# A change to a kernel

A Trainium2 kernel in raw Bass. Each change is traced through the code before it is run; then its result is given, and at the end why.

## The inputs

The reference program's inputs, by name, type and shape:

~~~text
x: float32 [8, 128, 256]
ctx_2048: float32 [8, 128, 256]
L0_xattn_Wi: float32 [768, 16]
L0_xattn_bi: float32 [16]
L0_xattn_Wf: float32 [768, 16]
L0_xattn_bf: float32 [16]
L0_xattn_ln_scale: float32 [256]
L0_ffn_w_gate: float32 [1024, 256]
L0_ffn_w_up: float32 [1024, 256]
L0_ffn_w_down: float32 [256, 1024]
~~~

## The kernel

This version passes the check below. Parts that the changes do not touch are left out, as marked.

~~~python
from contextlib import ExitStack
import numpy as np
import concourse.bass as bass
from concourse import mybir
P = 128
B, S, E, NH = 8, 128, 256, 16
DH = E // NH
I = 1024
NJ = 4
HG = NH // NJ
EC = E // P
IC = I // P
VW = 32
EPS_LN, EPS_M, EPS_Q = 1e-5, 1e-6, 1e-5
# ... lines 15 to 20 stand in the diff
F32 = mybir.dt.float32
BF16 = mybir.dt.bfloat16
def after(eng, sem, count):
# ... lines 24 to 30 stand in the diff
        def sem(name):
            return ctx.enter_context(nc.semaphore(name))
        bank = [ctx.enter_context(nc.psum_tensor(f"bank{i}", [P, 512], F32)) for i in range(4)]
        pair = [ctx.enter_context(nc.psum_tensor(f"pair{i}", [P, 1024], F32)) for i in range(2)]
        bank += [pair[0][:, 0:512], pair[0][:, 512:1024], pair[1][:, 0:512], pair[1][:, 512:1024]]
# ... lines 36 to 51 stand in the diff
        mv = sb("mv", [P, B, 2])
        veps = sb("veps", [P, B])
        rstd = sb("rstd", [P, B])
        qt = sb("qt", [P, EC, B, S])
        logits = sb("logits", [P, 2, HG, B, NJ])
        fabs = sb("fabs", [P, S])
# ... lines 58 to 64 left out
        mrow = sb("mrow", [P, S])
        parts = sb("parts", [P, 3, 2, S], BF16)
        rest = sb("rest", [P, 2, 2, S])
        enm = sb("enm", [P, HG, B, NJ])
        vsum = sb("vsum", [P, B * NH])
        vaug = sb("vaug", [P, B * NH, VW])
        glhs = sb("glhs", [15, B * NJ, S], BF16)
# ... lines 72 to 77 stand in the diff
        hout = sb("hout", [P, 2, NH, DH])
# ... lines 79 to 84 stand in the diff
        veps2 = sb("veps2", [P, 2])
        rstd2 = sb("rstd2", [P, 2])
        y = sb("y", [P, 2, E])
# ... lines 88 to 94 stand in the diff
        wsum = sb("wsum", [P, 3])
        wmean = sb("wmean", [P, 3])
        wthr = sb("wthr", [P, 2, 3])
        gsc = sb("gsc", [P, B])
        usc = sb("usc", [P, B])
        xqt = sb("xqt", [P, B, EC, P], BF16)
        sg = wf[0].rearrange("p (u n) -> p u n", u=2)
        hqi = wf[1][:, 0:512].bitcast(BF16)
        hqt = wf[1][:, 512:1024].bitcast(BF16)
        inter = qt[:, 0, :, :].rearrange("p b s -> p (b s)")
        bf1 = cmat[:, 0:2, :].rearrange("p a n -> p (a n)")
        bf2 = cmat[:, 2:4, :].rearrange("p a n -> p (a n)")
        it = dt_[:, 0:2, :].rearrange("p a n -> p (a n)")
# ... lines 108 to 115 stand in the diff
        zero_ok = sem("zero_ok")
        identb_ok = sem("identb_ok")
        indb_ok = sem("indb_ok")
        wkv_ok = sem("wkv_ok")
# ... lines 120 to 122 left out
        rstd_ok = sem("rstd_ok")
        xn_ok = sem("xn_ok")
# ... lines 125 to 130 stand in the diff
        fexp_ok = sem("fexp_ok")
# ... lines 132 to 134 left out
        mrowt_ok = sem("mrowt_ok")
# ... lines 136 to 138 left out
        parts_out = sem("parts_out")
        rows_in = sem("rows_in")
        vsum_ok = sem("vsum_ok")
        vaug_ok = sem("vaug_ok")
        wabs_ok = sem("wabs_ok")
        wtot_ok = sem("wtot_ok")
        wmean_ok = sem("wmean_ok")
        wthr_ok = sem("wthr_ok")
# ... lines 147 to 149 left out
        expo_ok = sem("expo_ok")
        exp_ok = sem("exp_ok")
        mask_ok = sem("mask_ok")
        qk_ok = sem("qk_ok")
        c_ok = sem("c_ok")
# ... lines 155 to 167 left out
        hout_ok = sem("hout_ok")
        hln_ok = sem("hln_ok")
        x1_ok = sem("x1_ok")
# ... lines 171 to 177 left out
        yrec_ok = sem("yrec_ok")
# ... lines 179 to 186 stand in the diff
        inter_ok = sem("inter_ok")
        bf1_ok = sem("bf1_ok")
        bf2_ok = sem("bf2_ok")
        itp_ok = sem("itp_ok")
        it_ok = sem("it_ok")
        had_ok = sem("had_ok")
# ... lines 193 to 195 left out
        hk_ok = sem("hk_ok")
        hq_ok = sem("hq_ok")
        hqi_ok = sem("hqi_ok")
# ... lines 199 to 206 left out
        qk_bank = bank[0:4]
        expo_bank = bank[4:6]
# ... lines 209 to 222 stand in the diff
            sp.wait_ge(indb_ok, 1)
            for h in range(HG):
# ... lines 225 to 242 stand in the diff
            for u in range(2):
# ... lines 244 to 283 stand in the diff
                nc.scalar.copy(hts[:, :], pvt[:, :]).then_inc(hts_ok, 1)
            def square(b):
# ... lines 286 to 332 stand in the diff
            nc.gpsimd.memset(mhalf[:, :], -0.5).then_inc(pool_const, 1)
            for n in range(2):
                sl = slice(4 * n, 4 * n + 4)
# ... lines 336 to 339 left out
                pool.wait_ge(pool_const, 2)
                nc.gpsimd.tensor_tensor(rstd[:, sl], veps[:, sl], mhalf[:, 0:4], ALU.pow).then_inc(rstd_ok, 1)
            nc.gpsimd.memset(glhs[:, :, :], 1.0).then_inc(pool_const, 1)
            nc.gpsimd.memset(vaug[:, :, DH:VW], 0.0).then_inc(zero_ok, 1)
            pool.wait_ge(zero_ok, 1)
            nc.gpsimd.memset(vaug[:, :, DH:DH + 1], 1.0).then_inc(pool_const, 1)
            pool.wait_ge(vsum_ok, 2)
            nc.gpsimd.tensor_tensor(vaug[:, :, 0:DH], v[:, :, :],
# ... lines 348 to 355 stand in the diff
                u = b % 2
# ... lines 357 to 362 stand in the diff
                nc.gpsimd.tensor_tensor(small[:, u, 6, sl], small[:, u, 5, sl], mhalf[:, sl], ALU.pow
                                        ).then_inc(hrs_ok, 1)
                if half == 1:
# ... lines 366 to 419 stand in the diff
                for c in range(EC):
# ... lines 421 to 452 stand in the diff
                after(pe, hts_ok, b)
                for h in range(HG):
                    last = nc.tensor.matmul(pvt[VW * h:VW * h + VW, S * j:S * j + S],
                                            vaug[:, NH * b + HG * j + h, :], cmat[:, j, S * h:S * h + S],
                                            start=True, stop=True)
                last.then_inc(pv_ok, 1)
# ... lines 459 to 484 stand in the diff
                    after(pe, hqt_ok, b - 1)
                else:
                    after(pe, outb_ok, b - 1)
                for k in range(4 * half, 4 * half + 4):
                    last = nc.tensor.transpose(tr2[:, P * k:P * k + P], bf2[:, P * k:P * k + P], ident[:, :])
                last.then_inc(itp_ok, 1)
# ... lines 491 to 497 stand in the diff
                for hf in range(2):
                    for c in range(EC):
                        last = nc.tensor.matmul(banks[hf][:, :], xqt[:, b, c, :],
                                                wq[n][:, I * c + 512 * hf:I * c + 512 * hf + 512],
                                                start=(c == 0), stop=(c == EC - 1))
                last.then_inc(gate_ok if n == 0 else up_ok, 1)
            def hadamard(b):
                pe.wait_ge(it_ok, 2 * (b + 1))
# ... lines 506 to 510 left out
                last.then_inc(had_ok, 1)
            def ints_transposed(b):
                pe.wait_ge(hqi_ok, b + 1)
                pe.wait_ge(it_ok, 2 * min(b + 2, B) - (1 if b + 1 < B else 0))
# ... lines 515 to 517 left out
                last.then_inc(hqtp_ok, 1)
            def down(b):
                pe.wait_ge(hqt_ok, b + 1)
                pe.wait_ge(it_ok, 2 * min(b + 2, B))
                for k in range(IC):
                    last = nc.tensor.matmul(tr2[:, 512:512 + E], hqt[:, P * k:P * k + P],
                                            wq[2][:, E * k:E * k + E], start=(k == 0), stop=(k == IC - 1))
                last.then_inc(down_ok, 1)
# ... lines 526 to 545 stand in the diff
        @block.vector
        def _(dve):
            for n in range(2):
# ... lines 549 to 551 left out
                for b in range(4 * n, 4 * n + 4):
# ... lines 553 to 563 stand in the diff
                    chunked = xn[:, b, :].rearrange("p (c j r) -> p j c r", j=NJ, c=EC)
# ... lines 565 to 580 stand in the diff
                                    ).then_inc(gate_step, 1)
# ... lines 582 to 585 left out
            dve.wait_ge(pool_const, 1)
# ... lines 587 to 595 left out
            nc.vector.tensor_scalar(gm[:, 1, :], mrun[:, :], -1.0, None, ALU.mult).then_inc(gate_step, 1)
            nc.vector.tensor_tensor(mrow[:, :], mrun[:, :], fcum[:, :], ALU.add).then_inc(mrow_ok, 1)
            dve.wait_ge(gate_step, 6)
            for n in range(3):
                cur = gm[:, :, :] if n == 0 else rest[:, n - 1, :, :]
                nc.vector.tensor_copy(parts[:, n, :, :], cur).then_inc(parts_ok, 1)
                if n < 2:
                    dve.wait_ge(parts_ok, n + 1)
# ... lines 604 to 616 stand in the diff
                                        ).then_inc(wneg_ok, 1)
                dve.wait_ge(wneg_ok, n + 1)
                nc.vector.scalar_tensor_tensor(out=wq[n][:, :], in0=wf[n][:, :], scalar=wthr[:, 0, n:n + 1],
                                               in1=wneg[:, :], op0=ALU.is_gt, op1=ALU.subtract
# ... lines 621 to 629 stand in the diff
                if b == 0:
                    dve.wait_ge(enm_ok, 1)
                dve.wait_ge(hsq_ok, b + 1)
                after(dve, hfac_ok, b - 1)
# ... lines 634 to 640 left out
                nc.vector.tensor_tensor(sm[:, 0, :], nat[:, :, DH], sm[:, 0, :], ALU.max).then_inc(den_ok, 1)
# ... lines 642 to 646 left out
                nc.vector.tensor_tensor(sm[:, 3, :], sm[:, 1, :], sm[:, 1, :], ALU.mult).then_inc(rden2_ok, 1)
                dve.wait_ge(rden2_ok, b + 1)
                dve.wait_ge(hvar_ok, b + 1)
                nc.vector.tensor_tensor(sm[:, 4, :], sm[:, 3, :], sm[:, 2, :], ALU.mult).then_inc(hvr_ok, 1)
# ... lines 651 to 661 stand in the diff
                nc.vector.bn_stats(stats2[:, u, :], x1[:, b, :]).then_inc(stats2_ok, 1)
                dve.wait_ge(stats2_ok, b + 1)
                nc.vector.bn_aggr(mv2[:, u, :], stats2[:, u, :]).then_inc(mv2_ok, 1)
                dve.wait_ge(mv2_ok, b + 1)
                nc.vector.tensor_scalar(y[:, u, :], x1[:, b, :], mv2[:, u, 0:1], None, ALU.subtract
                                        ).then_inc(y_ok, 1)
                dve.wait_ge(y_ok, b + 1)
                nc.vector.tensor_reduce(tiny[:, u, 0:1], y[:, u, :], AX.X, ALU.max, apply_absolute_value=True
                                        ).then_inc(ymax_ok, 1)
            def quantise_tokens(b):
                u = b % 2
                ti = tiny[:, u, :]
                dve.wait_ge(rstd2_ok, b + 1)
                dve.wait_ge(ymax_ok, b + 1)
                nc.vector.tensor_scalar(ti[:, 1:2], ti[:, 0:1], rstd2[:, u:u + 1], EPS_Q, ALU.mult, ALU.max
# ... lines 677 to 716 stand in the diff
                after(dve, bf1_ok, 2 * b)
                for hf in range(2):
                    last = nc.vector.tensor_tensor(inter[:, 512 * hf:512 * hf + 512], up2[hf][:, :],
                                                   sg[:, b % 2, 512 * hf:512 * hf + 512], ALU.mult)
                last.then_inc(inter_ok, 1)
            def butterflies(b):
                dve.wait_ge(inter_ok, b + 1)
                after(dve, bf2_ok, 2 * b)
                nc.vector.tensor_tensor(bf1[:, 0:512], inter[:, 0:512], inter[:, 512:I], ALU.add
                                        ).then_inc(bf1_ok, 1)
                nc.vector.tensor_tensor(bf1[:, 512:I], inter[:, 0:512], inter[:, 512:I], ALU.subtract
                                        ).then_inc(bf1_ok, 1)
                dve.wait_ge(bf1_ok, 2 * (b + 1))
                after(dve, itp_ok, 2 * b)
                s4 = bf1[:, :].rearrange("p (a m n) -> p m a n", a=2, m=2)
                d4 = bf2[:, :].rearrange("p (a m n) -> p m a n", a=2, m=2)
                nc.vector.tensor_tensor(d4[:, 0, :, :], s4[:, 0, :, :], s4[:, 1, :, :], ALU.add
                                        ).then_inc(bf2_ok, 1)
                nc.vector.tensor_tensor(d4[:, 1, :, :], s4[:, 0, :, :], s4[:, 1, :, :], ALU.subtract
                                        ).then_inc(bf2_ok, 1)
            def hidden_scale(b):
                u = b % 2
                ft = ftiny[:, u, :]
                dve.wait_ge(had_ok, b + 1)
# ... lines 741 to 750 left out
                nc.vector.tensor_scalar(ft[:, 3:4], ft[:, 2:3], usc[:, b:b + 1], QB, ALU.mult, ALU.mult
                                        ).then_inc(hk_ok, 1)
            def hidden_ints(b):
                dve.wait_ge(hq_ok, b + 1)
                after(dve, hqtp_ok, b)
                nc.vector.tensor_scalar(hqi[:, :], hq[:, :], MAGIC, QB - 1, ALU.subtract, ALU.min
                                        ).then_inc(hqi_ok, 1)
            def result(b):
                u = b % 2
                dve.wait_ge(down_ok, b + 1)
                after(dve, out_done[u], 16 * (b // 2))
# ... lines 762 to 769 stand in the diff
                    hidden_scale(i + 1)
# ... lines 771 to 774 left out
def kernel(**inputs):
# ... lines 776 to 778 left out
    rows = np.arange(E).reshape(NJ, EC, 32).transpose(1, 0, 2).reshape(EC, P)
    ctx_n = f["ctx_2048"]
    wif = np.concatenate([f["L0_xattn_Wi"], f["L0_xattn_Wf"]], axis=1).reshape(3, E, 2 * NH)
    i128 = np.arange(P)
    parity = (i128[:, None] & i128[None, :])
    bits = np.zeros_like(parity)
# ... lines 785 to 813 stand in the diff
~~~

## The check

Each version is built for the chip and then run in the instruction-level simulator with its race detector on. The run must end, and the outputs must be finite and agree with the reference within bounds. A version can fail by a data race, a semaphore race, a deadlock, NaN or inf, wrong values, a read of memory that it has not written, or a refusal by the build. The simulator fills memory that was never written with NaN and refuses most reads of bytes that still belong to an earlier tile.

## Change 1, to the kernel above

~~~diff
--- before.py
+++ after.py
@@ -15,6 +15,8 @@
 QB = 128.0
 MAGIC = 12582912.0
 LOWEST = -3.0e38
+FIRST = P + 6 * 2 * NH + 4
+SECOND = 4 * P + E + HG * S
 ALU = mybir.AluOpType
 ACT = mybir.ActivationFunctionType
 AX = mybir.AxisListType
@@ -24,7 +26,7 @@
     if isinstance(count, int) and count <= 0:
         return
     eng.wait_ge(sem, count)
-def build(nc, x_h, ctx_h, ctxt_h, wgate_h, bias_h, ln_h, wg_h, wu_h, wd_h, ident_h, had_h, ind_h, par_h, out_h, scratch):
+def build(nc, x_h, ctx_h, ctxt_h, first_h, second_h, wg_h, wu_h, wd_h, out_h, scratch):
     with ExitStack() as ctx:
         def sb(name, shape, dt=F32):
             return ctx.enter_context(nc.sbuf_tensor(name, shape, dt))
@@ -36,16 +38,18 @@
         x = sb("x", [P, B, E])
         v = sb("v", [P, B * NH, DH])
         ctxt = sb("ctxt", [P, EC, B, S])
-        wgate = sb("wgate", [P, 3 * EC, 2 * NH])
+        first = sb("first", [P, FIRST])
+        second = sb("second", [P, SECOND])
+        ident = first[:, 0:P]
+        wgate = first[:, P:P + 6 * 2 * NH].rearrange("p (c w) -> p c w", c=3 * EC)
+        bias = first[:, FIRST - 4:FIRST - 2]
+        par = first[:, FIRST - 2:FIRST]
+        had = second[:, 0:4 * P]
+        ln = second[:, 4 * P:4 * P + E]
+        ind = second[0:12, 4 * P + E:SECOND]
         wkv = sb("wkv", [P, EC, 2 * NH])
-        bias = sb("bias", [P, 2])
-        ln = sb("ln", [P, E])
-        ident = sb("ident", [P, P])
         identb = sb("identb", [P, P], BF16)
-        had = sb("had", [P, 4 * P])
-        ind = sb("ind", [12, HG * S])
         indb = sb("indb", [12, HG * S], BF16)
-        par = sb("par", [P, 2])
         ones = sb("ones", [P, P])
         mhalf = sb("mhalf", [P, NH])
         stats = sb("stats", [P, B, 6])
@@ -72,6 +76,8 @@
         grhs = sb("grhs", [15, HG, B * NJ, S], BF16)
         kr = sb("kr", [P, 2, 2, EC, S])
         dt_ = sb("dt", [P, NJ, HG * S])
+        dtiles = [dt_[:, j, :] for j in range(NJ)] + [v[:, 32 * j:32 * j + 32, :].rearrange("p h d -> p (h d)")
+                                                      for j in range(NJ)]
         cmat = sb("cmat", [P, NJ, HG * S])
         hsq = sb("hsq", [P, 2, NH, DH])
         small = sb("small", [P, 2, 8, NH])
@@ -79,6 +85,7 @@
         hln = sb("hln", [P, 2, E])
         x1 = sb("x1", [P, B, E])
         xn = x1
+        logit_rows = cmat[0:2 * NH, 0:2, :]
         hts = sb("hts", [P, HG * S])
         stats2 = sb("stats2", [P, 2, 6])
         mv2 = sb("mv2", [P, 2, 2])
@@ -88,7 +95,6 @@
         tiny = sb("tiny", [P, 2, 8])
         yq = sb("yq", [P, 2, E])
         xq = sb("xq", [P, B, E], BF16)
-        stok = sb("stok", [P, B])
         wf = [sb(f"wf{n}", [P, 2048]) for n in range(3)]
         wneg = sb("wneg", [P, 2048], BF16)
         wq = [sb(f"wq{n}", [P, 2048], BF16) for n in range(3)]
@@ -108,8 +114,8 @@
         hq = dt_[:, 2:4, :].rearrange("p a n -> p (a n)")
         ftiny = sb("ftiny", [P, 2, 6])
         outb = sb("outb", [P, 2, E])
-        const_in = sem("const_in")
-        wgate_in = sem("wgate_in")
+        first_in = sem("first_in")
+        second_in = sem("second_in")
         ctxt_in = sem("ctxt_in")
         v_in = sem("v_in")
         pool_const = sem("pool_const")
@@ -125,6 +131,8 @@
         qtp_ok = sem("qtp_ok")
         qt_ok = sem("qt_ok")
         logitp_ok = sem("logitp_ok")
+        logitr_ok = sem("logitr_ok")
+        logitn_ok = sem("logitn_ok")
         logit_ok = sem("logit_ok")
         gatep_ok = sem("gatep_ok")
         fabs_ok = sem("fabs_ok")
@@ -179,8 +187,7 @@
         yk_ok = sem("yk_ok")
         yq_ok = sem("yq_ok")
         xq_ok = sem("xq_ok")
-        xqt_in = sem("xqt_in")
-        tokscale_ok = sem("tokscale_ok")
+        xqt_in = [sem(f"xqt_in{b}") for b in range(B)]
         gate_ok = sem("gate_ok")
         up_ok = sem("up_ok")
         silu_ok = sem("silu_ok")
@@ -209,14 +216,14 @@
         pvt = bank[6]
         nat = bank[7].rearrange("p (h w) -> p h w", w=VW)
         gate2, up2 = bank[0:2], bank[2:4]
-        had2, tr2 = pair[0], pair[1]
+        tr2, had2 = pair[0], pair[1]
         groups = [(b, j) for b in range(B) for j in range(NJ)]
         NG = len(groups)
         @block.sync
         def _(sp):
             for n in range(2):
                 sp.dma_start(x[:, 4 * n:4 * n + 4, :], x_h[:, 4 * n:4 * n + 4, :]).then_inc(x_in[n], 16)
-            sp.dma_start(ctxt[:, :, :, :], ctxt_h).then_inc(ctxt_in, 16)
+            sp.dma_start(second[:, :], second_h).then_inc(second_in, 16)
             sp.dma_start(v[:, :, :], ctx_h).then_inc(v_in, 16)
             for n, w_h in enumerate((wg_h, wu_h, wd_h)):
                 sp.dma_start(wf[n][:, :], w_h).then_inc(wf_in[n], 16)
@@ -225,18 +232,16 @@
                 sp.dma_start(grhs[0:12, h, :, :], indb[:, S * h:S * h + S].rearrange("r (o s) -> r o s", o=1)
                              .to_broadcast([12, B * NJ, S])).then_inc(ind_in, 16)
             sp.wait_ge(parts_ok, 3)
-            for h in range(HG):
-                sp.dma_start(scratch[h].rearrange("n o g t -> g n o t"), parts[32 * h:32 * h + 32, :, :, :]
-                             ).then_inc(parts_out, 16)
-            sp.wait_ge(parts_out, 16 * HG)
+            sp.dma_start(scratch, parts[:, :, :, :]).then_inc(parts_out, 16)
+            sp.wait_ge(parts_out, 16)
             sp.wait_ge(pool_const, 3)
-            sp.dma_start(grhs[12:15, :, :, :].rearrange("n h g s -> n h (g s)"),
-                         scratch[:, :, 1, :, :].rearrange("h n g s -> n h (g s)")).then_inc(rows_in, 16)
-            sp.dma_start(glhs[0:12, :, :].rearrange("r g t -> r (g t)"),
-                         scratch[:, :, 0, :, :].rearrange("h n g t -> (h n) (g t)")).then_inc(rows_in, 16)
+            sp.dma_start(grhs[12:15, :, :, :].rearrange("n h g s -> n (h g) s"),
+                         scratch[:, :, 1, :].rearrange("p n s -> n p s")).then_inc(rows_in, 16)
+            sp.dma_start(glhs[0:4, :, :], scratch[:, 0, 0, :].rearrange("(h g) t -> h g t", h=HG)
+                         ).then_inc(rows_in, 16)
             for b in range(B):
                 sp.wait_ge(xq_ok, b + 1)
-                sp.dma_start_transpose(xqt[:, b, :, :], xq[:, b, :]).then_inc(xqt_in, 16)
+                sp.dma_start_transpose(xqt[:, b, :, :], xq[:, b, :]).then_inc(xqt_in[b], 16)
             for b in range(B):
                 sp.wait_ge(outb_ok, b + 1)
                 sp.dma_start(out_h[:, b, :], outb[:, b % 2, :]).then_inc(out_done[b % 2], 16)
@@ -244,40 +249,47 @@
                 sp.wait_ge(out_done[u], 16 * B // 2)
         @block.scalar
         def _(act):
-            act.dma_start(ident[:, :], ident_h).then_inc(const_in, 16)
-            act.dma_start(wgate[:, :, :], wgate_h).then_inc(wgate_in, 16)
-            for dst, src in ((par[:, :], par_h), (bias[:, :], bias_h), (ind[:, :], ind_h),
-                             (ln[:, :], ln_h.to_broadcast([P, E])), (had[:, :], had_h)):
-                act.dma_start(dst, src).then_inc(const_in, 16)
+            act.dma_start(first[:, :], first_h).then_inc(first_in, 16)
+            act.dma_start(ctxt[:, :, :, :], ctxt_h).then_inc(ctxt_in, 16)
             for b in range(B):
                 act.wait_ge(qtp_ok, b + 1)
                 nc.scalar.copy(qt[:, :, b, :], bank[4 + b % 2][:, 0:E].rearrange("p (c s) -> p c s", c=EC)
                                ).then_inc(qt_ok, 1)
             def masked_k(b):
                 if b == 0:
-                    act.wait_ge(const_in, 16 * 6)
+                    act.wait_ge(first_in, 16)
                     act.wait_ge(ctxt_in, 16)
-                after(act, qk_ok, NJ * (b - 1))
+                after(act, qk_ok, b - 1)
                 for e in range(2):
                     nc.scalar.activation(kr[:, b % 2, e, :, :], ctxt[:, :, b, :], ACT.Copy, scale=par[:, e:e + 1]
                                          ).then_inc(k_ok, 1)
+            for hf in range(2):
+                act.wait_ge(logitp_ok, hf + 1)
+                nc.scalar.copy(logit_rows[:, hf, :], bank[hf][0:2 * NH, :]).then_inc(logitr_ok, 1)
             masked_k(0)
-            masked_k(1)
             act.wait_ge(gatep_ok, 1)
-            nc.scalar.activation(fabs[:, :], bank[1][:, 0:S], ACT.Abs, bias=bias[:, 1:2]).then_inc(fabs_ok, 1)
+            nc.scalar.activation(fabs[:, :], bank[3][:, 0:S], ACT.Abs, bias=bias[:, 1:2]).then_inc(fabs_ok, 1)
             act.wait_ge(fabs_ok, 1)
             nc.scalar.activation(fexp[:, :], fabs[:, :], ACT.Exp, scale=-1.0).then_inc(fexp_ok, 1)
             act.wait_ge(fexp_ok, 1)
             nc.scalar.activation(fln[:, :], fexp[:, :], ACT.Ln, bias=1.0).then_inc(fln_ok, 1)
             act.wait_ge(mrowt_ok, 1)
-            nc.scalar.activation(enm[:, :, :, :].rearrange("p h b j -> p (h b j)"), bank[3][:, 0:P], ACT.Exp,
+            nc.scalar.activation(enm[:, :, :, :].rearrange("p h b j -> p (h b j)"), bank[1][:, 0:P], ACT.Exp,
                                  scale=-1.0).then_inc(enm_ok, 1)
+            masked_k(1)
             for n in range(3):
                 act.wait_ge(wf_in[n], 16)
                 if n > 0:
                     act.wait_ge(wabs_ok, n)
                 nc.scalar.activation(wneg[:, :], wf[n][:, :], ACT.Abs, accum_out=wsum[:, n:n + 1]
                                      ).then_inc(wabs_ok, 1)
+                if n == 0:
+                    act.wait_ge(parts_out, 16)
+                    act.wait_ge(pool_const, 3)
+                    for k in range(1, 3):
+                        act.dma_start(glhs[HG * k:HG * k + HG, :, :],
+                                      scratch[:, k, 0, :].rearrange("(h g) t -> h g t", h=HG)
+                                      ).then_inc(rows_in, 16)
             def evacuate(b):
                 act.wait_ge(pv_ok, NJ * (b + 1))
                 after(act, nat_ok, b)
@@ -286,47 +298,51 @@
                 act.wait_ge(nat_ok, b + 1)
                 after(act, hvar_ok, b - 1)
                 nc.scalar.activation(hsq[:, b % 2, :, :], nat[:, :, 0:DH], ACT.Square).then_inc(hsq_ok, 1)
-            for n in range(NG + 4):
-                if n < NG:
-                    b, j = groups[n]
+            def exps(b):
+                if b == 1:
+                    act.wait_ge(vaug_ok, 1)
+                for j in range(NJ):
+                    n = NJ * b + j
                     act.wait_ge(expo_ok, n + 1)
-                    after(act, c_ok, n - NJ + 1)
-                    nc.scalar.activation(dt_[:, j, :], expo_bank[n % 2][:, :], ACT.Exp).then_inc(exp_ok, 1)
-                    if j == 2 and 0 < b < B - 1:
-                        masked_k(b + 1)
-                if n % NJ == 3 and n >= NJ:
-                    evacuate(n // NJ - 1)
-                if n % NJ == 1 and n >= 2 * NJ:
-                    square(n // NJ - 2)
-            square(B - 1)
-            act.wait_ge(tokscale_ok, 2)
-            for i in range(-2, B):
+                    after(act, c_ok, n - 2 * NJ + 1)
+                    nc.scalar.activation(dtiles[n % (2 * NJ)], expo_bank[n % 2][:, :], ACT.Exp).then_inc(exp_ok, 1)
+            exps(0)
+            for b in range(B + 1):
+                if b >= 1:
+                    square(b - 1)
+                if b + 1 < B:
+                    exps(b + 1)
+                if b + 2 < B:
+                    masked_k(b + 2)
+                if b < B:
+                    evacuate(b)
+            def silu(b):
+                act.wait_ge(gate_ok, b + 1)
+                after(act, inter_ok, b - 1)
+                for hf in range(2):
+                    nc.scalar.activation(sg[:, b % 2, 512 * hf:512 * hf + 512], gate2[hf][:, :], ACT.Silu,
+                                         scale=gsc[:, b:b + 1]).then_inc(silu_ok, 1)
+            def channels(b, half):
+                act.wait_ge(itp_ok, 2 * b + 1 + half)
+                after(act, had_ok, b)
+                nc.scalar.copy(it[:, 512 * half:512 * half + 512], tr2[:, 512 * half:512 * half + 512]
+                               ).then_inc(it_ok, 1)
+            for i in range(-3, B):
                 if 0 <= i + 1 < B:
-                    b = i + 1
-                    act.wait_ge(itp_ok, 2 * b + 1)
-                    after(act, had_ok, b)
-                    nc.scalar.copy(it[:, 0:512], tr2[:, 0:512]).then_inc(it_ok, 1)
-                if i + 2 < B:
-                    b = i + 2
-                    act.wait_ge(gate_ok, b + 1)
-                    after(act, inter_ok, b - 1)
-                    for hf in range(2):
-                        nc.scalar.activation(sg[:, b % 2, 512 * hf:512 * hf + 512], gate2[hf][:, :], ACT.Silu,
-                                             scale=gsc[:, b:b + 1]).then_inc(silu_ok, 1)
+                    channels(i + 1, 0)
+                if i >= 0:
+                    act.wait_ge(hk_ok, i + 1)
+                    after(act, hqi_ok, i)
+                    nc.scalar.activation(hq[:, :], had2[:, :], ACT.Copy, bias=MAGIC, scale=ftiny[:, i % 2, 3:4]
+                                         ).then_inc(hq_ok, 1)
                 if 0 <= i + 1 < B:
-                    b = i + 1
-                    act.wait_ge(itp_ok, 2 * b + 2)
-                    nc.scalar.copy(it[:, 512:I], tr2[:, 512:I]).then_inc(it_ok, 1)
+                    channels(i + 1, 1)
                 if i >= 0:
                     act.wait_ge(hqtp_ok, i + 1)
                     after(act, down_ok, i)
                     nc.scalar.copy(hqt[:, :], tr2.bitcast(BF16)[:, 0:I]).then_inc(hqt_ok, 1)
-                if 0 <= i + 1 < B:
-                    b = i + 1
-                    act.wait_ge(hk_ok, b + 1)
-                    after(act, hqi_ok, b)
-                    nc.scalar.activation(hq[:, :], had2[:, :], ACT.Copy, bias=MAGIC, scale=ftiny[:, b % 2, 3:4]
-                                         ).then_inc(hq_ok, 1)
+                if i + 3 < B:
+                    silu(i + 3)
         @block.gpsimd
         def _(pool):
             nc.gpsimd.memset(ones[:, :], 1.0).then_inc(pool_const, 1)
@@ -348,8 +364,9 @@
                                     vsum[:, :].rearrange("p (h o) -> p h o", o=1).to_broadcast([P, B * NH, DH]),
                                     ALU.add).then_inc(vaug_ok, 1)
             def select(b, j):
-                pool.wait_ge(exp_ok, NJ * b + j + 1)
-                d = dt_[:, j, :].rearrange("p (h s) -> p h s", h=HG)
+                n = NJ * b + j
+                pool.wait_ge(exp_ok, n + 1)
+                d = dtiles[n % (2 * NJ)].rearrange("p (h s) -> p h s", h=HG)
                 nc.gpsimd.affine_select(out=d, in_=d, compare_op=ALU.is_ge, fill=0.0, base=0,
                                         pattern=[[0, HG], [1, S]], channel_multiplier=-1).then_inc(mask_ok, 1)
             def head_factor(b, half):
@@ -357,6 +374,7 @@
                 sl = slice(8 * half, 8 * half + 8)
                 if half == 0:
                     pool.wait_ge(hvr_ok, b + 1)
+                    after(pool, hout_ok, b - 1)
                     nc.gpsimd.tensor_scalar(small[:, u, 5, :], small[:, u, 4, :], 1.0 / DH, EPS_M, ALU.mult,
                                             ALU.add).then_inc(hve_ok, 1)
                     pool.wait_ge(hve_ok, b + 1)
@@ -366,54 +384,27 @@
                     pool.wait_ge(hrs_ok, 2 * b + 2)
                     nc.gpsimd.tensor_tensor(small[:, u, 7, :], small[:, u, 6, :], small[:, u, 1, :], ALU.mult
                                             ).then_inc(hfac_ok, 1)
-            def scaled(b):
-                u = b % 2
-                pool.wait_ge(hout_ok, b + 1)
-                after(pool, x1_ok, b - 1)
-                nc.gpsimd.tensor_tensor(hln[:, u, :], hout[:, u, :, :].rearrange("p h d -> p (h d)"), ln[:, :],
-                                        ALU.mult).then_inc(hln_ok, 1)
             def rstd_ffn(b):
                 u = b % 2
                 pool.wait_ge(mv2_ok, b + 1)
-                after(pool, yk_ok, 2 * (b - 1))
+                after(pool, yk_ok, 3 * (b - 1))
                 nc.gpsimd.tensor_scalar(veps2[:, u:u + 1], mv2[:, u, 1:2], EPS_LN, 1.0, ALU.add, ALU.mult
                                         ).then_inc(veps2_ok, 1)
                 pool.wait_ge(veps2_ok, b + 1)
                 nc.gpsimd.tensor_tensor(rstd2[:, u:u + 1], veps2[:, u:u + 1], mhalf[:, 0:1], ALU.pow
                                         ).then_inc(rstd2_ok, 1)
-            pool.wait_ge(const_in, 16 * 6)
-            for b in range(B + 3):
-                if b < B:
-                    select(b, 0)
-                if 0 <= b - 2 < B:
-                    head_factor(b - 2, 0)
-                if b < B:
-                    select(b, 1)
-                if 0 <= b - 2 < B:
-                    head_factor(b - 2, 1)
-                if b < B:
-                    select(b, 2)
-                if 0 <= b - 3:
-                    rstd_ffn(b - 3)
-                if b < B:
-                    select(b, 3)
-                if 0 <= b - 2 < B:
-                    scaled(b - 2)
+            for b in range(-1, B + 2):
+                if b + 1 < B:
+                    for j in range(NJ):
+                        select(b + 1, j)
+                if 0 <= b - 1 < B:
+                    head_factor(b - 1, 0)
+                    head_factor(b - 1, 1)
+                if 0 <= b - 2:
+                    rstd_ffn(b - 2)
         @block.tensor
         def _(pe):
-            pe.wait_ge(const_in, 16 * 6)
-            pe.wait_ge(wkv_ok, 1)
-            pe.wait_ge(ctxt_in, 16)
-            logit_bank = bank[0].rearrange("p (b w) -> p b w", b=16)[:, 0:B, :]
-            def logits_of(b):
-                pe.wait_ge(qt_ok, b + 1)
-                for c in range(EC):
-                    nc.tensor.matmul(logit_bank[:, b, :], ctxt[:, c, b, :], wkv[:, c, :], start=(c == 0),
-                                     stop=False)
-                for c in range(EC):
-                    last = nc.tensor.matmul(logit_bank[:, b, :], qt[:, c, b, :], wgate[:, c, :], start=False,
-                                            stop=(c == EC - 1))
-                last.then_inc(logitp_ok, 1)
+            pe.wait_ge(first_in, 16)
             for b in range(B):
                 pe.wait_ge(xn_ok, b + 1)
                 after(pe, qt_ok, b - 1)
@@ -421,32 +412,44 @@
                     last = nc.tensor.transpose(bank[4 + b % 2][:, P * c:P * c + P], xn[:, b, P * c:P * c + P],
                                                ident[:, :])
                 last.then_inc(qtp_ok, 1)
-                if b > 0:
-                    logits_of(b - 1)
-            logits_of(B - 1)
+            pe.wait_ge(wkv_ok, 1)
+            pe.wait_ge(ctxt_in, 16)
+            for hf in range(2):
+                for c in range(EC):
+                    nc.tensor.matmul(bank[hf][0:2 * NH, :], wkv[:, c, :], ctxt[:, c, 4 * hf:4 * hf + 4, :],
+                                     start=(c == 0), stop=False)
+                pe.wait_ge(qt_ok, 4 * hf + 4)
+                for c in range(EC):
+                    last = nc.tensor.matmul(bank[hf][0:2 * NH, :], wgate[:, c, :], qt[:, c, 4 * hf:4 * hf + 4, :],
+                                            start=False, stop=(c == EC - 1))
+                last.then_inc(logitp_ok, 1)
+            for hf in range(2):
+                pe.wait_ge(logitr_ok, hf + 1)
+                for b in range(4):
+                    last = nc.tensor.transpose(bank[2][:, 2 * NH * (4 * hf + b):2 * NH * (4 * hf + b) + 2 * NH],
+                                               logit_rows[:, hf, S * b:S * b + S], ident[0:2 * NH, 0:2 * NH])
+            last.then_inc(logitn_ok, 1)
             pe.wait_ge(logit_ok, 2)
-            for n in range(2):
-                last = nc.tensor.transpose(bank[2 - n][:, 0:S],
+            for n, to in enumerate((bank[0], bank[3])):
+                last = nc.tensor.transpose(to[:, 0:S],
                                            logits[:, n, :, :, :].rearrange("p h b j -> p (h b j)"), ident[:, :])
             last.then_inc(gatep_ok, 1)
             pe.wait_ge(mrow_ok, 1)
-            nc.tensor.transpose(bank[3][:, 0:P], mrow[:, :], ident[:, :]).then_inc(mrowt_ok, 1)
-            pe.wait_ge(wabs_ok, 3)
-            pe.wait_ge(pool_const, 1)
-            nc.tensor.matmul(bank[7][:, 0:3], ones[:, :], wsum[:, :], start=True, stop=True).then_inc(wtot_ok, 1)
+            nc.tensor.transpose(bank[1][:, 0:P], mrow[:, :], ident[:, :]).then_inc(mrowt_ok, 1)
             def exponent(n):
                 after(pe, exp_ok, n - 1)
                 nc.tensor.matmul(expo_bank[n % 2][:, :], glhs[:, n, :], grhs[:, :, n, :], start=True, stop=True
                                  ).then_inc(expo_ok, 1)
-            def scores(b, j):
-                after(pe, c_ok, NJ * (b - 1) + j + 1)
+            def scores(b):
+                after(pe, c_ok, NJ * b)
                 pe.wait_ge(k_ok, 2 * (b + 1))
-                rows = slice(32 * j, 32 * j + 32)
                 for c in range(EC):
                     for e in range(2):
                         h = 2 * c + e
-                        last = nc.tensor.matmul(qk_bank[j][:, S * h:S * h + S], kr[rows, b % 2, e, c, :],
-                                                qt[rows, c, b, :], start=True, stop=True)
+                        for j in range(NJ):
+                            rows = slice(32 * j, 32 * j + 32)
+                            last = nc.tensor.matmul(qk_bank[j][:, S * h:S * h + S], kr[rows, b % 2, e, c, :],
+                                                    qt[rows, c, b, :], start=True, stop=True)
                 last.then_inc(qk_ok, 1)
             def values(b, j):
                 pe.wait_ge(c_ok, NJ * b + j + 1)
@@ -459,26 +462,32 @@
             def natural(b):
                 pe.wait_ge(hts_ok, b + 1)
                 after(pe, hout_ok, b)
+                if b == 0:
+                    pe.wait_ge(wmean_ok, 1)
                 for j in range(NJ):
                     last = nc.tensor.transpose(bank[7][:, P * j:P * j + P], hts[:, P * j:P * j + P], ident[:, :])
                 last.then_inc(nat_ok, 1)
-            pe.wait_ge(rows_in, 32)
+            pe.wait_ge(rows_in, 16 * 4)
             pe.wait_ge(ind_in, 16 * HG)
             pe.wait_ge(pool_const, 4)
             pe.wait_ge(enm_ok, 1)
-            pe.wait_ge(wmean_ok, 1)
-            pe.wait_ge(vaug_ok, 1)
-            exponent(0)
-            exponent(1)
-            for n in range(NG + 4):
-                if n + 2 < NG:
-                    exponent(n + 2)
-                if n < NG:
-                    scores(*groups[n])
-                if n % NJ == 3 and n >= NJ:
-                    natural(n // NJ - 1)
-                if 0 <= n - 2 < NG:
-                    values(*groups[n - 2])
+            for n in range(NJ):
+                exponent(n)
+            for b in range(B):
+                scores(b)
+                if b == 0:
+                    pe.wait_ge(wabs_ok, 3)
+                    nc.tensor.matmul(bank[7][:, 0:3], ones[:, :], wsum[:, :], start=True, stop=True
+                                     ).then_inc(wtot_ok, 1)
+                if b >= 1:
+                    natural(b - 1)
+                if b + 1 < B:
+                    for n in range(NJ * (b + 1), NJ * (b + 2)):
+                        exponent(n)
+                if b == 0:
+                    pe.wait_ge(vaug_ok, 1)
+                for j in range(NJ):
+                    values(b, j)
             def transposed(b, half):
                 if half == 0:
                     pe.wait_ge(bf2_ok, 2 * (b + 1))
@@ -491,7 +500,7 @@
             def project(b, n):
                 banks = gate2 if n == 0 else up2
                 if n == 0:
-                    pe.wait_ge(xqt_in, 16 * B)
+                    pe.wait_ge(xqt_in[b], 16)
                     after(pe, silu_ok, 2 * b)
                 else:
                     after(pe, inter_ok, b)
@@ -526,20 +535,22 @@
             pe.wait_ge(identb_ok, 1)
             pe.wait_ge(c_ok, NG)
             pe.wait_ge(exp_ok, NG)
-            pe.wait_ge(hout_ok, B)
             pe.wait_ge(wq_ok, 3)
-            for i in range(-2, B):
+            for i in range(-3, B):
                 if 0 <= i + 1 < B:
                     transposed(i + 1, 0)
-                if i + 2 < B:
-                    project(i + 2, 0)
+                if i + 3 < B:
+                    project(i + 3, 0)
+                    project(i + 3, 1)
+                if i == -3:
+                    natural(B - 1)
                 if 0 <= i + 1 < B:
                     transposed(i + 1, 1)
-                if i + 2 < B:
-                    project(i + 2, 1)
                 if i >= 0:
                     ints_transposed(i)
                 if 0 <= i + 1 < B:
+                    if i == -1:
+                        pe.wait_ge(hout_ok, B)
                     hadamard(i + 1)
                 if i >= 0:
                     down(i)
@@ -553,11 +564,9 @@
                     dve.wait_ge(stats_ok, b + 1)
                     nc.vector.bn_aggr(mv[:, b, :], stats[:, b, :]).then_inc(mv_ok, 1)
                 if n == 0:
-                    dve.wait_ge(wgate_in, 16)
+                    dve.wait_ge(first_in, 16)
                     nc.vector.tensor_tensor(wkv[:, :, :], wgate[:, EC:2 * EC, :], wgate[:, 2 * EC:3 * EC, :],
                                             ALU.add).then_inc(wkv_ok, 1)
-                    dve.wait_ge(const_in, 16 * 6)
-                    nc.vector.tensor_copy(indb[:, :], ind[:, :]).then_inc(indb_ok, 1)
                     nc.vector.tensor_copy(identb[:, :], ident[:, :]).then_inc(identb_ok, 1)
                 dve.wait_ge(rstd_ok, n + 1)
                 for b in range(4 * n, 4 * n + 4):
@@ -565,16 +574,18 @@
                     nc.vector.tensor_scalar(chunked, x[:, b, :].rearrange("p (j c r) -> p j c r", j=NJ, c=EC),
                                             mv[:, b, 0:1], rstd[:, b:b + 1], ALU.subtract, ALU.mult
                                             ).then_inc(xn_ok, 1)
+            dve.wait_ge(second_in, 16)
+            nc.vector.tensor_copy(indb[:, :], ind[:, :]).then_inc(indb_ok, 1)
             dve.wait_ge(v_in, 16)
             nc.vector.tensor_reduce(vsum[:, :], v[:, :, :], AX.X, ALU.add).then_inc(vsum_ok, 1)
             dve.wait_ge(vsum_ok, 1)
             nc.vector.tensor_scalar(vsum[:, :], vsum[:, :], -1.0 / DH, None, ALU.mult).then_inc(vsum_ok, 1)
-            dve.wait_ge(logitp_ok, B)
+            dve.wait_ge(logitn_ok, 1)
             for n in range(2):
                 nc.vector.tensor_copy(logits[:, 1 - n, :, :, :].rearrange("p h b j -> p b j h"),
-                                      bank[0].rearrange("p (b w) -> p b w", b=16)[:, 0:B, NH * (1 - n):NH * (2 - n)]
+                                      bank[2].rearrange("p (b w) -> p b w", b=16)[:, 0:B, NH * (1 - n):NH * (2 - n)]
                                       .rearrange("p b (j h) -> p b j h", h=HG)).then_inc(logit_ok, 1)
-            ig, fg = bank[2][:, 0:S], bank[1][:, 0:S]
+            ig, fg = bank[0][:, 0:S], bank[3][:, 0:S]
             dve.wait_ge(gatep_ok, 1)
             dve.wait_ge(fabs_ok, 1)
             nc.vector.tensor_scalar(fmin[:, :], fg, bias[:, 1:2], 0.0, ALU.add, ALU.min
@@ -604,13 +615,14 @@
                     nc.vector.tensor_tensor(rest[:, n, :, :], cur, parts[:, n, :, :], ALU.subtract
                                             ).then_inc(gate_step, 1)
                     dve.wait_ge(gate_step, 7 + n)
-            dve.wait_ge(wtot_ok, 1)
-            nc.vector.tensor_scalar(wmean[:, :], bank[7][:, 0:3], 1.0 / (E * I), EPS_Q, ALU.mult, ALU.max
-                                    ).then_inc(wmean_ok, 1)
-            dve.wait_ge(wmean_ok, 1)
-            nc.vector.tensor_scalar(wthr[:, 0, :], wmean[:, :], 0.5, None, ALU.mult).then_inc(wthr_ok, 1)
-            nc.vector.tensor_scalar(wthr[:, 1, :], wmean[:, :], -0.5, None, ALU.mult).then_inc(wthr_ok, 1)
-            dve.wait_ge(wthr_ok, 2)
+            def thresholds():
+                dve.wait_ge(wtot_ok, 1)
+                nc.vector.tensor_scalar(wmean[:, :], bank[7][:, 0:3], 1.0 / (E * I), EPS_Q, ALU.mult, ALU.max
+                                        ).then_inc(wmean_ok, 1)
+                dve.wait_ge(wmean_ok, 1)
+                nc.vector.tensor_scalar(wthr[:, 0, :], wmean[:, :], 0.5, None, ALU.mult).then_inc(wthr_ok, 1)
+                nc.vector.tensor_scalar(wthr[:, 1, :], wmean[:, :], -0.5, None, ALU.mult).then_inc(wthr_ok, 1)
+                dve.wait_ge(wthr_ok, 2)
             def quantise_weight(n):
                 after(dve, wq_ok, n)
                 nc.vector.tensor_scalar(wneg[:, :], wf[n][:, :], wthr[:, 1, n:n + 1], None, ALU.is_lt
@@ -621,9 +633,10 @@
                                                ).then_inc(wq_ok, 1)
             def weighted(b, j):
                 dve.wait_ge(mask_ok, NJ * b + j + 1)
-                dve.wait_ge(qk_ok, NJ * b + j + 1)
+                dve.wait_ge(qk_ok, b + 1)
                 after(dve, pv_ok, NJ * (b - 1) + j + 1)
-                nc.vector.tensor_tensor(cmat[:, j, :], qk_bank[j][:, :], dt_[:, j, :], ALU.mult).then_inc(c_ok, 1)
+                nc.vector.tensor_tensor(cmat[:, j, :], qk_bank[j][:, :], dtiles[(NJ * b + j) % (2 * NJ)],
+                                        ALU.mult).then_inc(c_ok, 1)
             def head_stats(b):
                 u = b % 2
                 sm = small[:, u, :, :]
@@ -651,11 +664,13 @@
             def head_out(b):
                 u = b % 2
                 dve.wait_ge(hfac_ok, b + 1)
-                after(dve, hln_ok, b - 1)
                 f = small[:, u, 7, :].rearrange("p (h o) -> p h o", o=1).to_broadcast([P, NH, DH])
                 nc.vector.tensor_tensor(hout[:, u, :, :], nat[:, :, 0:DH], f, ALU.mult).then_inc(hout_ok, 1)
             def ffn_stats(b):
                 u = b % 2
+                dve.wait_ge(hout_ok, b + 1)
+                nc.vector.tensor_tensor(hln[:, u, :], hout[:, u, :, :].rearrange("p h d -> p (h d)"), ln[:, :],
+                                        ALU.mult).then_inc(hln_ok, 1)
                 dve.wait_ge(hln_ok, b + 1)
                 nc.vector.tensor_tensor(x1[:, b, :], x[:, b, :], hln[:, u, :], ALU.add).then_inc(x1_ok, 1)
                 dve.wait_ge(x1_ok, b + 1)
@@ -677,40 +692,19 @@
                                         ).then_inc(yclip_ok, 1)
                 dve.wait_ge(yclip_ok, b + 1)
                 nc.vector.reciprocal(ti[:, 2:3], ti[:, 1:2]).then_inc(yrec_ok, 1)
-                nc.vector.tensor_scalar(stok[:, b:b + 1], ti[:, 1:2], 1.0 / QB, None, ALU.mult).then_inc(yk_ok, 1)
+                nc.vector.tensor_scalar(gsc[:, b:b + 1], ti[:, 1:2], wmean[:, 0:1], 1.0 / QB, ALU.mult, ALU.mult
+                                        ).then_inc(yk_ok, 1)
+                nc.vector.tensor_scalar(usc[:, b:b + 1], ti[:, 1:2], wmean[:, 1:2], 1.0 / (QB * 32.0), ALU.mult,
+                                        ALU.mult).then_inc(yk_ok, 1)
                 dve.wait_ge(yrec_ok, b + 1)
                 nc.vector.tensor_scalar(ti[:, 3:4], ti[:, 2:3], rstd2[:, u:u + 1], QB, ALU.mult, ALU.mult
                                         ).then_inc(yk_ok, 1)
-                dve.wait_ge(yk_ok, 2 * (b + 1))
+                dve.wait_ge(yk_ok, 3 * (b + 1))
                 nc.vector.tensor_scalar(yq[:, u, :], y[:, u, :], ti[:, 3:4], MAGIC, ALU.mult, ALU.add
                                         ).then_inc(yq_ok, 1)
                 dve.wait_ge(yq_ok, b + 1)
                 nc.vector.tensor_scalar(xq[:, b, :], yq[:, u, :], MAGIC, QB - 1, ALU.subtract, ALU.min
                                         ).then_inc(xq_ok, 1)
-            quantise_weight(0)
-            for b in range(B + 3):
-                if b < B:
-                    weighted(b, 0)
-                if 0 <= b - 3:
-                    ffn_stats(b - 3)
-                if b < B:
-                    weighted(b, 1)
-                    weighted(b, 2)
-                if 0 <= b - 2 < B:
-                    head_out(b - 2)
-                if b < B:
-                    weighted(b, 3)
-                if 0 <= b - 3:
-                    quantise_tokens(b - 3)
-                if 0 <= b - 1 < B:
-                    head_stats(b - 1)
-                if b in (0, 1):
-                    quantise_weight(b + 1)
-            dve.wait_ge(yk_ok, 2 * B)
-            nc.vector.tensor_scalar(gsc[:, :], stok[:, :], wmean[:, 0:1], None, ALU.mult).then_inc(tokscale_ok, 1)
-            nc.vector.tensor_scalar(usc[:, :], stok[:, :], wmean[:, 1:2], 1.0 / 32.0, ALU.mult, ALU.mult
-                                    ).then_inc(tokscale_ok, 1)
-            dve.wait_ge(tokscale_ok, 2)
             def product(b):
                 dve.wait_ge(silu_ok, 2 * (b + 1))
                 dve.wait_ge(up_ok, b + 1)
@@ -762,8 +756,33 @@
                 nc.vector.scalar_tensor_tensor(out=outb[:, u, :], in0=tr2[:, 512:512 + E],
                                                scalar=ftiny[:, u, 4:5], in1=x1[:, b, :], op0=ALU.mult,
                                                op1=ALU.add).then_inc(outb_ok, 1)
+            for b in range(B):
+                if 0 <= b - 2:
+                    head_out(b - 2)
+                for j in range(NJ):
+                    weighted(b, j)
+                if b == 0:
+                    thresholds()
+                if 0 <= b - 1:
+                    head_stats(b - 1)
+                if 0 <= b - 2:
+                    ffn_stats(b - 2)
+                if 0 <= b - 3:
+                    quantise_tokens(b - 3)
+                if b < 3:
+                    quantise_weight(b)
+            head_out(B - 2)
+            head_stats(B - 1)
+            ffn_stats(B - 2)
+            quantise_tokens(B - 3)
+            product(0)
+            head_out(B - 1)
+            ffn_stats(B - 1)
+            quantise_tokens(B - 2)
+            butterflies(0)
+            quantise_tokens(B - 1)
             for i in range(-2, B):
-                if i + 2 < B:
+                if 1 <= i + 2 < B:
                     product(i + 2)
                     butterflies(i + 2)
                 if 0 <= i + 1 < B:
@@ -785,29 +804,32 @@
     for n in range(7):
         bits ^= (parity >> n) & 1
     h128 = (1 - 2 * bits).astype(np.float32)
+    bias = np.stack([np.broadcast_to(f[k].reshape(NJ, HG).T[:, None, :], (HG, B, NJ)).reshape(P)
+                     for k in ("L0_xattn_bi", "L0_xattn_bf")], axis=1)
+    parity_of = np.stack([(i128 // DH) % 2 == 0, (i128 // DH) % 2 == 1], axis=1).astype(np.float32)
+    parity_of = parity_of / np.float32(np.sqrt(DH))
+    indicator = np.zeros((P, HG * S), np.float32)
+    indicator[0:3 * HG] = np.repeat(np.tile(np.eye(HG, dtype=np.float32), (3, 1)), S, axis=1)
     arrays = {
         "x_in_dram": f["x"].transpose(1, 0, 2),
         "ctx_in_dram": ctx_n.transpose(1, 0, 2).reshape(S, B * NH, DH),
         "ctxt_in_dram": ctx_n[:, :, rows].transpose(3, 2, 0, 1),
-        "wgate_in_dram": wif[:, rows, :].reshape(3 * EC, P, 2 * NH).transpose(1, 0, 2),
-        "bias_in_dram": np.stack([np.broadcast_to(f[k].reshape(NJ, HG).T[:, None, :], (HG, B, NJ)).reshape(P)
-                                  for k in ("L0_xattn_bi", "L0_xattn_bf")], axis=1),
-        "ln_in_dram": f["L0_xattn_ln_scale"].reshape(1, E),
+        "first_in_dram": np.concatenate([
+            np.eye(P, dtype=np.float32),
+            wif[:, rows, :].reshape(3 * EC, P, 2 * NH).transpose(1, 0, 2).reshape(P, 6 * 2 * NH),
+            bias, parity_of], axis=1),
+        "second_in_dram": np.concatenate([
+            h128, h128, h128, -h128, np.broadcast_to(f["L0_xattn_ln_scale"], (P, E)), indicator], axis=1),
         "wg_in_dram": f["L0_ffn_w_gate"].T.reshape(EC, P, I).transpose(1, 0, 2).reshape(P, EC * I),
         "wu_in_dram": f["L0_ffn_w_up"].T.reshape(EC, P, I).transpose(1, 0, 2).reshape(P, EC * I),
         "wd_in_dram": f["L0_ffn_w_down"].T.reshape(IC, P, E).transpose(1, 0, 2).reshape(P, IC * E),
-        "ident_in_dram": np.eye(P, dtype=np.float32),
-        "had_in_dram": np.concatenate([h128, h128, h128, -h128], axis=1),
-        "ind_in_dram": np.repeat(np.repeat(np.eye(HG, dtype=np.float32), 3, axis=0), S, axis=1),
-        "par_in_dram": np.stack([(i128 // DH) % 2 == 0, (i128 // DH) % 2 == 1], axis=1).astype(np.float32)
-        / np.float32(np.sqrt(DH)),
     }
     arrays = {k: np.ascontiguousarray(a) for k, a in arrays.items()}
     nc = bacc.Bacc("TRN2", target_bir_lowering=False, num_devices=1)
     args = [nc.dram_tensor(k, a.shape, mybir.dt.from_np(a.dtype), kind="ExternalInput").ap()
             for k, a in arrays.items()]
     out = nc.dram_tensor("out_dram", (S, B, E), F32, kind="ExternalOutput").ap()
-    scratch = nc.dram_tensor("parts_scratch", (HG, 3, 2, B * NJ, S), BF16, kind="Internal").ap()
+    scratch = nc.dram_tensor("parts_scratch", (P, 3, 2, S), BF16, kind="Internal").ap()
     build(nc, *args, out, scratch)
     r = run(nc, [arrays], core_ids=[0])
     return np.ascontiguousarray(r.results[0]["out_dram"].transpose(1, 0, 2))
~~~

### Trace

1. Hunks in order.
 - `first`/`second` packed tiles replace eight constants and `stok`.
 - `dtiles` gains four slots inside `v`; `logit_rows` aliases `cmat[0:32, 0:2]`.
 - Semaphores: `first_in`, `second_in`, `logitr_ok`, `logitn_ok`, eight `xqt_in`.
 - `tr2`/`had2` swap PSUM pairs.
 - SP and ACT queues: one scratch store, four row loads on `rows_in`.
 - ACT: logits copies, new main loop, `silu`/`channels` tail.
 - Pool: `select` over eight slots, `scaled` moved to DVE.
 - PE: logits as rows then transposed, whole-batch `scores`, natural(7) and projections moved.
 - DVE: per-token `gsc`/`usc`, `thresholds`, new order.
 - Host: packed arrays.

2. Packing. FIRST = 128+192+4 = 324; the host concatenates 128, 192, 2, 2. Bias at 320:322 and par at 322:324 match. SECOND = 512+256+512 = 1280, with `ind` in rows 0..11. SBUF: added 1296+5120 = 6416 bytes; removed 768+8+1024+512+2048+2048+8+32 = 6448. Net shrinkage.

3. Who waits for the constants? PE, DVE and ACT each wait `first_in`. `ln` and `ind` are read by DVE after `dve.wait_ge(second_in, 16)`. `had` is read by PE with no printed direct wait, but PE waits `ind_in` 64, whose DMAs follow SP's `indb_ok`, which follows DVE's `second_in`. Pool lost its `const_in` wait together with its only printed use of these constants, `ln`.

4. Logits. Bank hf rows 0:32 receive wkv (2 matmuls, first with start) then wgate (stop). N is 4*128 = 512, one bank. `qt_ok` 4 and 8 come from ACT copies that precede its `logitp_ok` waits, so no circle. ACT copies to `logit_rows`; PE waits `logitr_ok` hf+1 and transposes [32,128] into bank 2 at column 32*(4hf+b), with a 32x32 identity. DVE reads the same (b=16, w=32) layout after `logitn_ok`. Then banks 0 and 3 receive gates, after `logitr_ok` 2 and `logit_ok` 2. ACT reads bank 3; DVE reads it only after `fabs_ok`. Bank 1 receives mrow's transpose; PE waits `enm_ok` before scores touch banks 0..3. `cmat` is next written by `weighted`, behind `qk_ok`, later on PE than the transposes. No overlap remains.

5. Gate rows. Partition p is h*32+g. `glhs` rows 4k+h receive part k of head h; the indicator row 4k+h is `eye` tiled three times, hence head h. Rows 12..14 of `glhs` stay ones against the three parts in `grhs`. Both queues wait `parts_out` 16 and `pool_const` 3 before loading, which supplies the completion wait that the Trainium skill's DMA page requires between dependent DMAs. `rows_in` is waited only at its full total, 4*16 = 64, so no partial count can satisfy it.

6. Does `v` get overwritten early? Slots 4..7 are 32*16 = 512 columns each. The first such write is exps(1), behind `act.wait_ge(vaug_ok, 1)`; that Pool read waits `vsum_ok` 2, so DVE's reduction is over too. Reuse: n = 8 waits `c_ok` 1, n = 31 waits `c_ok` 24, which is weighted n = 23 in the same slot. Closed by `n - 2 * NJ + 1`.

7. `kr`: masked_k(2) waits `qk_ok` 1 = scores(0), same slot. `scores(b)` waits `c_ok` 4b, freeing all four banks. Row tiles j write different banks j, as the PSUM page of the Trainium skill demands of different row tiles.

8. Can the attention loop lock? First trips: exponents 2 and 3 need exps(0), which ACT reaches after the weight sums; those need `parts_out`, from DVE's gate chain. PE then waits `wabs_ok` 3, issued before exps(0). DVE reaches `thresholds` after weighted(0), which does not need `wmean`. natural(0) waits `wmean_ok` before overwriting bank 7.
 Middle b = 4: natural(3) needs evacuate(3) and head_out(2); DVE runs head_out(2) first in its trip 4, needing Pool's head_factor(2) after select(4). Select(4) needs exps(4), in ACT's trip 3 after square(2), needing natural(2) in PE trip 3. Every edge points backwards.

9. Last trips. natural(7) sits after project(0,1). project(0) needs `xqt_in[0]`, hence quantise_tokens(0) in DVE's trip 3, and wq 3 from trip 2. head_out(6) precedes head_stats(7), so natural(7) gets `hout_ok` 7. product(0) needs silu(0), after ACT's square(7), which needs natural(7): available. project(1,1) waits `inter_ok` 1 from product(0). transposed(0,0) waits butterflies(0), after quantise_tokens(6), whose rstd_ffn(6) follows head_factor(7); head_stats(7) is already done. No cycle.

10. Feed-forward steady state, i = 2: PE transposes block 3, projects 5, then ints_transposed(2). project(5,1) waits `inter_ok` 5 = product(4), first in DVE trip 2. ACT does channels(3,0), hq(2), channels(3,1), hqt(2), silu(5). hq(2) needs `hk_ok` 3, from had(2) in the preceding trip. If the unprinted DVE lines place hidden_ints(i+1) before result(i), it needs hq(i+1), which needs transposed(i+2,0), after down(i): that does not depend on result(i). At i = 7 only hq, hqt, ints and down remain on ACT and PE.

11. PSUM in the tail: `tr2` is banks 4 and 5, freed by `exp_ok` NG. `had2` is banks 6 and 7; hadamard(0) waits `hout_ok` 8. Could hadamard(i+1) overwrite before hq(i) reads? ints_transposed(i) waits `hqi_ok` i+1 just before, and that follows hq(i). The gate and up banks wait `c_ok` NG.

12. Aliases. `inter` overlays `qt` and `bf1`/`bf2` overlay `cmat`: product(0) waits `up_ok`, which PE posts after scores(7) and values(7), and the TensorE page of the Trainium skill has matmuls completing in program order. `it` overlays slots 0..3, used last by batch 6, before `c_ok` 32.

13. Scales. `gsc` = ti*wmean/QB and `usc` = ti*wmean/(QB*32), as before. DVE waited `wmean_ok` in `thresholds`. `yk_ok` rises three per token; Pool waits 3(b-1) and xq waits 3(b+1). silu's read of `gsc` follows xq, the transpose and gate. `y`, `mv2` and `rstd2` slots: ffn_stats(7) comes after quantise_tokens(5), which waited `rstd2_ok` 6 (Pool's read of `mv2`) and `yq_ok` 6 (DVE's own read of `y`), and Pool waits `yk_ok` 18 before it rewrites `rstd2`; closed. Removed `hln_ok` and `x1_ok` waits guarded a Pool access that is now DVE's own, with `hout_ok` and `hln_ok` still waited before the reads.

14. No fault follows from the printed lines. The riskiest new access is exps(1) over `v`, closed by `act.wait_ge(vaug_ok, 1)`; the second is the reordered tail, whose edges all point backwards. The forecast is a pass, with the remaining doubt in the unprinted lines.

Verdict before the run: it passes the check (chance of passing: 87 in 100).

### Result

The version passed the check.

## Why change 1 passed

A near version failed with a data race:

~~~text
RaceCondition: Single-core race (core 0)
WRITE(v) without proper synchronization with prior op READ(v) which is Pool instruction #15, but this WRITE is only synchronized with Pool instructions through #14.
Prior Instruction I-446 :  PL TensorTensor wait:S[vsum_ok]>=2 out=[dt.float32@vaug_set:[[4096, 128], [32, 128], [1, 16]]] in=[dt.float32@v_set:[[2048, 128], [1, 2048]], dt.float32@vsum_set:[[128, 128], [1, 128], [0, 16]]] op=AluOpType.add  update:S[vaug_ok]++1
Current Instruction I-163 : ACT Activation wait:S[expo_ok]>=5 out=[dt.float32@v_set:[[2048, 128], [1, 512]]] in=[dt.float32@pair0_set:[[1024, 128], [1, 512]], 0, 1, 0] func=ActivationFunctionType.Exp  update:S[exp_ok]++1
~~~

From that version to this one:

~~~diff
--- before.py
+++ after.py
@@ -260,5 +260,5 @@
                     act.wait_ge(first_in, 16)
                     act.wait_ge(ctxt_in, 16)
-                after(act, qk_ok, NJ * (b - 1))
+                after(act, qk_ok, b - 1)
                 for e in range(2):
                     nc.scalar.activation(kr[:, b % 2, e, :, :], ctxt[:, :, b, :], ACT.Copy, scale=par[:, e:e + 1]
@@ -300,4 +300,6 @@
                 nc.scalar.activation(hsq[:, b % 2, :, :], nat[:, :, 0:DH], ACT.Square).then_inc(hsq_ok, 1)
             def exps(b):
+                if b == 1:
+                    act.wait_ge(vaug_ok, 1)
                 for j in range(NJ):
                     n = NJ * b + j
~~~

The easiest break was the new use of `v`. `dtiles` slots 4 to 7 are views of `v`, 512 columns each, and `exps(1)` is the first to write them (n = 4 to 7). Pool still reads all of `v` in the `vaug` addition, which posts `vaug_ok`.

Nothing else orders that pair. n = 4 waits `expo_ok` 5; its `c_ok` count, n - 7, is not positive, so `after` returns. PE issues exponents 4 to 7 before its own `pe.wait_ge(vaug_ok, 1)`. The line that closes it is `act.wait_ge(vaug_ok, 1)` under `if b == 1`.

The near version lacks that line. Its message names the pair: I-446, the Pool addition reading `v`, and I-163, the Exp waiting `expo_ok` 5 and writing 512 columns of `v`. The deciding rule comes from the message and the Trainium skill's architecture page: engines are ordered only by semaphores.

The other differing line is a second repair. `scores` posts `qk_ok` once per batch, so `NJ * (b - 1)` would make `masked_k(2)` wait for 4, that is `scores(3)`. `scores(2)` already needs `k_ok` 6, which `masked_k(2)` supplies, so the near version would hang there (not run; the race came first). `b - 1` waits for `scores(0)`, which last read that `kr` slot.

On a chip. No chip run of this version is shown, and a pass in the simulator leaves that open.

The trace in hindsight. The forecast was right. Step 6 decided it, naming the `vaug_ok` wait that the near version lacks; step 7 closed the `qk_ok` count.

False steps:
- Step 1, "replace eight constants and `stok`": seven go into the packed tiles (`ident`, `wgate`, `bias`, `par`, `had`, `ln`, `ind`); `stok` is dropped.
- Step 12, "`it` overlays slots 0..3": `dt_[:, 0:2, :]` is slots 0 and 1; `hq` has 2 and 3.
- Step 13, "xq waits 3(b+1)": that `yk_ok` wait stands before `yq`; `xq` waits `yq_ok`.

Step 10 rested partly on left-out DVE lines. The pass settles that doubt, and the tail order of step 9, for the simulator.

To carry over. When a change lends a buffer's bytes to a new writer, find the last access by every engine, the new writer's own included, and by DMAs, and what puts the first write after it, here a semaphore wait. When a semaphore's posts go from per tile to per batch, recount each wait on it.
